# A change to a kernel

A Trainium2 kernel in Tile. Each change is traced through the code before it is run; then its result is given, and at the end why.

## The inputs

From the reference program:

~~~python
kernel_name = 'mk_xattn_ffn_d1_seqx_r8_18c863'
~~~

The reference program's inputs, by name, type and shape:

~~~text
x: float32 [8, 128, 512]
ctx_4096: float32 [8, 128, 512]
mask_1x1xSxS2_bk0: bool [1, 1, 128, 128]
L0_xattn_Wq: float32 [512, 4096]
L0_xattn_Wk: float32 [512, 1024]
L0_xattn_Wv: float32 [512, 1024]
L0_xattn_Wo: float32 [4096, 512]
L0_ffn_w1: float32 [1376, 512]
L0_ffn_w2: float32 [1376, 512]
L0_ffn_w3: float32 [512, 1376]
~~~

## The kernel

This version passes the check below.

~~~python
import math
from contextlib import ExitStack
import numpy as np
import concourse.bass as bass
import concourse.tile as tile
from concourse import mybir
from concourse.masks import make_identity
from concourse._compat import with_exitstack
F32 = mybir.dt.float32
F32R = mybir.dt.float32r
BF16 = mybir.dt.bfloat16
I32 = mybir.dt.int32
U8 = mybir.dt.uint8
AF = mybir.ActivationFunctionType
ALU = mybir.AluOpType
AX = mybir.AxisListType
P = 128
B, T, D = 8, 128, 512
NH, NKV, HD = 32, 8, 128
G = NH // NKV
H = 1376
KT = D // P
NHT = (H + P - 1) // P
EPS = 1e-5
ATTN_MULT = 0.08838834764831845
CAP = 30.0
BLK = 64
NF4 = np.array(
    [-1.0, -0.6961928009986877, -0.5250730514526367, -0.39491748809814453,
     -0.28444138169288635, -0.18477343022823334, -0.09105003625154495, 0.0,
     0.07958029955625534, 0.16093020141124725, 0.24611230194568634,
     0.33791524171829224, 0.44070982933044434, 0.5626170039176941,
     0.7229568362236023, 1.0], dtype=np.float32)
BOUNDS = (NF4[:-1] + NF4[1:]) * np.float32(0.5)
BIG = 2.0 ** 100
NEG = [i for i in range(15) if NF4[i] < 0]
POS = [i for i in range(15) if NF4[i + 1] > 0]
def tables():
    e = np.arange(0, HD, 2, dtype=np.float32)
    inv = (np.float32(1.0) / np.float32(10000.0) ** (e / np.float32(HD))).astype(np.float32)
    phase = np.arange(T, dtype=np.float32)[:, None] * inv[None, :]
    phase = np.tile(phase, (1, 2)).T
    cos, sin = np.cos(phase).astype(np.float32), np.sin(phase).astype(np.float32)
    sgn = sin.copy()
    sgn[:HD // 2] *= -1
    bias = np.array([np.nextafter(BOUNDS[i], np.float32(np.inf)) if i in NEG else -BOUNDS[i]
                     for i in range(15)] + [0], dtype=np.float32) * np.float32(BIG)
    return (np.ascontiguousarray(np.stack([cos, sgn])),
            np.ascontiguousarray(np.broadcast_to(bias, (P, 16))))
@with_exitstack
def block_kernel(ctx: ExitStack, tc: tile.TileContext, x, ctxt, mask, wq, wk, wv, wo, w1, w2, w3,
                 rope_tab, nf_bias, out):
    nc = tc.nc
    V, S, Q, E = nc.vector, nc.scalar, nc.gpsimd, nc.tensor
    cp = ctx.enter_context(tc.tile_pool(name="const", bufs=1))
    dram = ctx.enter_context(tc.tile_pool(name="dram", bufs=1, space=bass.MemoryType.DRAM))
    ps = ctx.enter_context(tc.tile_pool(name="ps", bufs=2, space=bass.MemoryType.PSUM))
    tp = ctx.enter_context(tc.tile_pool(name="tp", bufs=2))
    nf = ctx.enter_context(tc.tile_pool(name="nf", bufs=2))
    xp = ctx.enter_context(tc.tile_pool(name="xp", bufs=2))
    ctx.enter_context(tc.manual_schedule())
    def bank(tag, name):
        shape = [P, 1024 if tag == "pv" else 512]
        return ps.tile(shape, F32, tag=tag, name=name, bufs=2 if tag == "q" else 1)[:, :512]
    w12t_d = dram.tile([NHT, 2, P, 2, KT, P], F32, name="w12t_d")
    kr_d = dram.tile([NKV, 2, P, 512], F32, name="kr_d")
    v_d = dram.tile([NKV, P, B, HD], F32, name="v_d")
    dq3_d = dram.tile([P, 4 * H], F32, name="dq3_d")
    ident = cp.tile([P, P], F32, name="ident")
    make_identity(nc, ident)
    warm = bank("pv", "warm")
    for k in range(16):
        E.transpose(warm[:, k % 4 * P:(k % 4 + 1) * P], ident, ident)
    tab = cp.tile([P, 2, T], F32, name="tab")
    bias = cp.tile([P, 16], F32, name="bias")
    acc = [cp.tile([P, D], F32, name=f"acc{b}") for b in range(B)]
    def rsqrt(v, y, n, name):
        i = tp.tile([P, n], I32, tag="rs_i", name=f"i_{name}")
        t = tp.tile([P, n], F32, tag="rs_t", name=f"t_{name}")
        V.tensor_single_scalar(i, v.bitcast(I32), 1, op=ALU.logical_shift_right)
        V.tensor_scalar(y.bitcast(I32), i, -1.0, float(0x5F3759DF), ALU.mult, ALU.add)
        for _ in range(3):
            V.tensor_tensor(t, y, y, ALU.mult)
            V.scalar_tensor_tensor(t, t, -0.5, v, ALU.mult, ALU.mult)
            V.scalar_tensor_tensor(y, t, 1.5, y, ALU.add, ALU.mult)
    class LayerNorm:
        def __init__(self, bs, name):
            self.bs, self.name = list(bs), name
            self.mv = tp.tile([P, len(self.bs), 2], F32, tag="ln_mv", name=f"mv_{name}")
        def sums(self, b):
            st = tp.tile([P, 6], F32, tag="ln_st", name=f"st_{self.name}_{b}")
            V.bn_stats(st, acc[b])
            V.bn_aggr(self.mv[:, self.bs.index(b)], st)
        def finish(self):
            n = len(self.bs)
            self.y = tp.tile([P, n], F32, tag="ln_y", name=f"y_{self.name}")
            v = tp.tile([P, n], F32, tag="ln_v", name=f"v_{self.name}")
            V.tensor_single_scalar(v, self.mv[:, :, 1], EPS, op=ALU.add)
            rsqrt(v, self.y, n, self.name)
        def rows(self, b, tag="xn"):
            i = self.bs.index(b)
            xn = tp.tile([P, D], F32, tag=tag, name=f"xn_{self.name}_{b}")
            V.tensor_scalar(xn, acc[b], self.mv[:, i, 0:1], self.y[:, i:i + 1], ALU.subtract, ALU.mult)
            return xn
    def split(hi, lo, src, engine):
        S.copy(hi, src)
        engine.tensor_tensor(lo, src, hi, ALU.subtract)
    def transposed(hi, lo, src, name, tag):
        pt = bank(tag, f"pt_{name}")
        for k in range(KT):
            E.transpose(pt[:, k * P:(k + 1) * P], src[:, k * P:(k + 1) * P], ident)
        return lambda: split(hi, lo, pt.rearrange("p (k t) -> p k t", k=KT), V)
    def product(out, pairs):
        n = len(pairs)
        for i, ((ah, al), (bh, bl)) in enumerate(pairs):
            E.matmul(out, ah, bl, start=i == 0, stop=False)
            E.matmul(out, ah, bh, start=False, stop=False)
            E.matmul(out, al, bh, start=False, stop=i == n - 1)
    class Unit:
        def __init__(self, i):
            self.i, self.h, self.u = i, i if i < NHT else None, i - NHT
            self.n = 1024 if i < NHT else min(1024, 4 * H - self.u * 1024)
            self.nb = self.n // BLK
        def load(self):
            w = self.w = nf.tile([P, 1024], F32, tag="nf_w", name=f"w_{self.i}")[:, :self.n]
            if self.h is None:
                lo = self.u * 1024
                nc.sync.dma_start(w, w3.rearrange("(p e) h -> p (e h)", e=4)[:, lo:lo + self.n])
                return
            rows = slice(self.h * P, min(H, self.h * P + P))
            n = rows.stop - rows.start
            if n < P:
                Q.memset(w, 0.0)
            for j, src in enumerate((w1, w2)):
                nc.sync.dma_start(w[:n, j * D:(j + 1) * D], src[rows])
        def blocks(self, ap):
            return ap.rearrange("p (b k) -> p b k", k=BLK)
        def each(self, ap):
            return ap.unsqueeze(2).to_broadcast([P, self.nb, BLK])
        def scale(self):
            self.a = nf.tile([P, 16], F32, tag="nf_a", name=f"na_{self.i}")[:, :self.nb]
            r = self.r = nf.tile([P, 16], F32, tag="nf_r", name=f"nr_{self.i}")[:, :self.nb]
            V.tensor_reduce(self.a, self.blocks(self.w), AX.X, ALU.max, apply_absolute_value=True)
            V.tensor_single_scalar(r, self.a, 2.0 ** -126, op=ALU.max)
            V.reciprocal(r, r)
        def normalize(self):
            w = self.blocks(self.w)
            Q.tensor_tensor(w, w, self.each(self.r), ALU.mult)
        def bound(self, i):
            m = nf.tile([P, 1024], BF16, tag="nf_m", name=f"nm_{self.i}_{i}", bufs=3)[:, :self.n]
            up = i in POS
            S.activation(m, self.w, AF.Relu, bias=bias[:, i:i + 1], scale=BIG if up else -BIG)
            step = float(NF4[i + 1] - NF4[i])
            if i == NEG[-1]:
                self.c = ps.tile([P, 1024], F32, tag="c", name=f"nc_{self.i}", bufs=1)[:, :self.n]
                V.tensor_single_scalar(self.c, m, step, op=ALU.min)
            else:
                V.scalar_tensor_tensor(self.c, m, step, self.c, ALU.min,
                                       ALU.subtract if i == POS[0] else ALU.add)
        def finish(self):
            V.tensor_tensor(self.blocks(self.w), self.blocks(self.c), self.each(self.a), ALU.mult)
            if self.h is None:
                lo = self.u * 1024
                nc.sync.dma_start(dq3_d[:, lo:lo + self.n], self.w)
            else:
                fresh.extend(lambda tag, j=j: self.store(j, tag) for j in range(2))
        def store(self, j, tag):
            t = nf.tile([P, 2, KT, P], F32R, tag="nf_t", name=f"dqt_{self.h}_{j}")
            ready = transposed(t[:, 0], t[:, 1], self.w[:, j * D:(j + 1) * D], f"h{self.h}_{j}", tag)
            def later():
                ready()
                nc.sync.dma_start(w12t_d[self.h, j], t.bitcast(F32))
            stored.append(later)
    fresh, to_store, stored = [], [], []
    units = [Unit(i) for i in range(NHT + 6)]
    def quantize():
        for i, u in enumerate(units):
            for k, b in enumerate(NEG[::-1] + POS):
                u.bound(b)
                if i + 1 < len(units):
                    if k == 9 and i > 0:
                        units[i + 1].load()
                    if k == 12:
                        units[i + 1].scale()
                    if k == 13:
                        units[i + 1].normalize()
                if k == 14:
                    u.finish()
                yield
    stream = quantize()
    def pump(n):
        for _ in range(n):
            next(stream, None)
    def store(tag):
        if to_store:
            to_store.pop(0)(tag)
        to_store.extend(fresh)
        fresh.clear()
    def end_store():
        if stored:
            stored.pop()()
    def wide(name, pool=xp):
        return pool.tile([P, 2, KT, 512], F32R, tag="wide", name=name)
    wp = ctx.enter_context(tc.tile_pool(name="wp", bufs=2))
    a1 = ctx.enter_context(tc.tile_pool(name="a1", bufs=1))
    with ExitStack() as c1:
        xT = [wide(f"xT_{i}") for i in range(2)]
        cosq = a1.tile([P, T], F32, name="cosq")
        sgnq = a1.tile([P, T], F32, name="sgnq")
        mt = a1.tile([P, T], F32, name="mt")
        qr = {}
        raw_pool = []
        early = list(acc)
        def stage(src, shape, name):
            if early:
                raw = early.pop(0)
            else:
                raw = raw_pool[-1].tile([P, 512], F32, tag="raw", name=f"raw_{name}", bufs=3 if len(raw_pool) > 1 else 4)
            if len(shape) == 3:
                raw = raw.rearrange("p (k n) -> p k n", k=shape[1])
            nc.sync.dma_start(raw, src)
            return raw
        def columns(w, h, name):
            raw = stage(w[h], [P, KT, HD], name)
            t = wp.tile([P, 2, KT, HD], F32R, tag="wq", name=name, bufs=6)
            return t, lambda: split(t[:, 0], t[:, 1], raw, V if name == "wk_0" else Q)
        def rope(dst, src, cos, sgn, name, engine=None):
            hd = HD // 2
            every = lambda ap: ap.unsqueeze(1).to_broadcast([P, 4, T])
            src4 = src.rearrange("p (b t) -> p b t", t=T)
            c = tp.tile([P, 4, T], F32, tag="t1", name=f"rc_{name}")
            s = tp.tile([P, 4, T], F32, tag="t2", name=f"rs_{name}")
            S.copy(s[:hd], src4[hd:])
            S.copy(s[hd:], src4[:hd])
            V.tensor_tensor(c, src4, every(cos), ALU.mult)
            Q.tensor_tensor(s, s, every(sgn), ALU.mult)
            return lambda: (engine or Q).tensor_tensor(dst, c, s, ALU.add)
        wqt, todo = {}, {}
        def load_q(kv, g):
            wqt[kv, g], todo["q", kv, g] = columns(wq, kv * G + g, f"wq_{kv}_{g}")
        def q_proj(u, g):
            kv, half = divmod(u, 2)
            if g == 0:
                qr[u] = a1.tile([P, 4, G, T], F32, tag="qr", name=f"qr_{u}", bufs=2)
            pq = bank("q", f"pq_{u}_{g}")
            w, t = wqt[kv, g], xT[half]
            product(pq, [((w[:, 0, k], w[:, 1, k]), (t[:, 0, k], t[:, 1, k])) for k in range(KT)])
            return lambda: rope(qr[u][:, :, g, :], pq, cosq, sgnq, f"q{u}_{g}")
        with ExitStack() as c3:
            kv1 = c3.enter_context(tc.tile_pool(name="kv1", bufs=2))
            raw_pool.append(kv1)
            cT = [kv1.tile([P, KT, B * T], F32R, name=f"cT_{i}", bufs=1) for i in range(2)]
            wkt, wvt = {}, {}
            def load_c(half, k):
                cols = slice(half * 512, half * 512 + 512)
                raw = stage(ctxt[k * P:(k + 1) * P, cols], [P, 512], f"c_{half}_{k}")
                return lambda: split(cT[0][:, k, cols], cT[1][:, k, cols], raw, V)
            def load_v(j, k):
                raw = stage(wv[k * P:(k + 1) * P, j * 512:(j + 1) * 512], [P, 512], f"wv_{j}_{k}")
                if (j, k // 2) not in wvt:
                    wvt[j, k // 2] = kv1.tile([P, 2, 2, 512], F32R, tag="wv", name=f"wv_{j}_{k}", bufs=3)
                t = wvt[j, k // 2]
                return lambda: split(t[:, 0, k % 2], t[:, 1, k % 2], raw, (V, Q)[j])
            def load_k(kv, _):
                wkt[kv], later = columns(wk, kv, f"wk_{kv}")
                return later
            def load_first_q(g, _):
                load_q(0, g)
                return todo["q", 0, g]
            def k_proj(kv, half):
                cols = slice(half * 512, half * 512 + 512)
                pk = bank("q", f"pk_{kv}_{half}")
                w = wkt[kv]
                product(pk, [((w[:, 0, k], w[:, 1, k]), (cT[0][:, k, cols], cT[1][:, k, cols])) for k in range(KT)])
                def later():
                    kr = kv1.tile([P, 512], F32, tag="kr", name=f"kr_{kv}_{half}")
                    add = rope(kr.rearrange("p (b t) -> p b t", t=T), pk, tab[:, 0], tab[:, 1], f"k{kv}_{half}",
                               V if kv < 3 else Q)
                    def last():
                        add()
                        nc.sync.dma_start(kr_d[kv, half], kr)
                    return last
                return later
            def v_proj(j, b):
                own = slice(b * T, b * T + T)
                pv = bank(("pv", "wo")[b % 2], f"pvp_{j}_{b}")
                product(pv, [((cT[0][:, k, own], cT[1][:, k, own]),
                              (wvt[j, k // 2][:, 0, k % 2], wvt[j, k // 2][:, 1, k % 2])) for k in range(KT)])
                def later():
                    v = kv1.tile([P, 4, HD], F32, tag="v", name=f"v_{j}_{b}")
                    S.copy(v, pv.rearrange("p (a d) -> p a d", a=4))
                    return lambda: nc.sync.dma_start(
                        v_d[4 * j:4 * j + 4, :, b, :].rearrange("a p d -> p a d"), v)
                return later
            mk8 = a1.tile([P, T], U8, name="mk8")
            def masks():
                mf = tp.tile([P, P], F32, tag="xn", name="mf")
                V.tensor_copy(mf, mk8)
                ones = tp.tile([P, P], F32, tag="xn", name="ones")
                Q.memset(ones, 1.0)
                pm = bank("s", "pm")
                E.transpose(pm[:, :T], mf, ident)
                V.tensor_copy(mt, pm[:, :T])
                pa = bank("s", "pa")
                E.matmul(pa[:, :T], ones, mt, start=True, stop=True)
                some = tp.tile([P, T], F32, tag="t_some", name="some", bufs=1)
                V.tensor_single_scalar(some, pa[:, :T], 1.0, op=ALU.min)
                V.tensor_tensor(cosq, tab[:, 0], some, ALU.mult)
                V.tensor_tensor(sgnq, tab[:, 1], some, ALU.mult)
                V.tensor_scalar(some, some, -1.0, 1.0, ALU.mult, ALU.add)
                V.tensor_tensor(mt, mt, some, ALU.max)
            def normal(b):
                own = slice(b % 4 * T, b % 4 * T + T)
                return transposed(xT[b // 4][:, 0, :, own], xT[b // 4][:, 1, :, own], xn.pop(b), f"x{b}", "s")
            def first():
                units[0].scale()
                units[0].normalize()
            tiles = [("k", 0, 0), ("k", 1, 0), ("k", 2, 0), ("k", 0, 1), ("k", 1, 1), ("k", 2, 1),
                     ("v", 0, 0), ("v", 0, 1), ("k", 3, 0), ("v", 0, 2), ("k", 3, 1), ("v", 0, 3),
                     ("k", 4, 0), ("v", 0, 4), ("k", 4, 1), ("v", 0, 5), ("k", 5, 0), ("v", 0, 6),
                     ("k", 5, 1), ("v", 0, 7), ("k", 6, 0), ("k", 6, 1), ("k", 7, 0), ("v", 1, 0),
                     ("v", 1, 1), ("k", 7, 1)] + [("v", 1, b) for b in range(2, B)] + [("q", 0, g) for g in range(G)]
            make = {"k": k_proj, "v": v_proj, "q": q_proj}
            plan = [[] for _ in range(len(tiles) + 1)]
            def load_tab(*_):
                nc.sync.dma_start(tab, rope_tab.rearrange("c d t -> d c t"))
                return lambda: None
            load = {"t": load_tab, "k": load_k, "c": load_c, "v": load_v, "q": load_first_q}
            loads = [(-1, "k", 0, 0)] + [(-1, "c", 0, k) for k in range(KT)]
            loads += [(-1, "t", 0, 0), (-1, "k", 1, 0), (0, "k", 2, 0), (0, "c", 1, 0), (0, "c", 1, 1), (1, "c", 1, 2), (1, "c", 1, 3)]
            loads += [(2, "v", 0, 0), (2, "v", 0, 1), (3, "v", 0, 2), (3, "v", 0, 3), (5, "k", 3, 0), (9, "k", 4, 0)]
            loads += [(12, "k", 5, 0), (15, "k", 6, 0), (17, "v", 1, 0), (18, "v", 1, 1), (19, "k", 7, 0)]
            loads += [(20, "v", 1, 2), (21, "v", 1, 3)] + [(24 + 2 * g, "q", g, 0) for g in range(G)]
            ready = []
            def advance(n):
                while True:
                    while loads and (early or len(ready) < 4) and loads[0][0] < n + 7:
                        when, what, i, j = loads.pop(0)
                        ready.append((when, load[what](i, j)))
                    if not ready or ready[0][0] > n:
                        return
                    ready.pop(0)[1]()
            plan[2] += [lambda: nc.sync.dma_start(bias, nf_bias), units[0].load]
            plan[3] += [lambda: nc.sync.dma_start(mk8, mask)]
            plan[5] += [units[1].load]
            for b in range(B):
                plan[2 + b].append(lambda b=b: nc.sync.dma_start(acc[b], x[b]))
            ln = LayerNorm(range(B), "x")
            xn, turned = {}, {}
            advance(-1)
            for b in range(B):
                plan[10 + b].append(lambda b=b: ln.sums(b))
                plan[18 + 2 * b].append(lambda b=b: xn.update({b: ln.rows(b)}))
                plan[19 + 2 * b].append(lambda b=b: turned.update({b: normal(b)}))
                plan[20 + 2 * b].append(lambda b=b: turned[b]())
            plan[6].append(first)
            plan[8].append(masks)
            plan[17].append(ln.finish)
            evac, last = None, None
            for n, (what, i, j) in enumerate(tiles):
                done = evac() if evac else None
                evac = make[what](i, j)
                if last:
                    last()
                last = done
                advance(n)
                end_store()
                for f in plan[n]:
                    f()
                if n % 2 == 0 and n >= 20:
                    store("s")
                if n >= 8 and n != 17:
                    pump(1)
            last()
            evac()()
            for f in plan[len(tiles)]:
                f()
        at = c1.enter_context(tc.tile_pool(name="at", bufs=2))
        raw_pool.append(at)
        wot, krt, vt, em, aT, ad = {}, {}, {}, {}, {}, {}
        def load_o(kv, g):
            h = kv * G + g
            raw = stage(wo[h * HD:(h + 1) * HD], [P, D], f"wo_{kv}_{g}")
            t = wot[kv, g] = at.tile([P, 2, D], F32R, tag="wo", name=f"wo_{kv}_{g}", bufs=8)
            todo["o", kv, g] = lambda: split(t[:, 0], t[:, 1], raw, Q if kv else V)
        def load_kv(kv):
            for half in range(2):
                krt[kv, half] = at.tile([P, 512], F32, tag="kr", name=f"krt_{kv}_{half}", bufs=4)
                nc.sync.dma_start(krt[kv, half], kr_d[kv, half])
            vt[kv] = at.tile([P, B, HD + 1], F32, tag="v", name=f"vt_{kv}")
            nc.sync.dma_start(vt[kv][:, :, :HD], v_d[kv])
            Q.memset(vt[kv][:, :, HD:], 1.0)
        def where(i):
            u, bb = divmod(i, 4)
            return u, u // 2, (u % 2) * 4 + bb, bb
        def scores(i):
            u, kv, b, bb = where(i)
            pl = bank("s", f"pl_{i}")
            E.matmul(pl, krt[kv, u % 2][:, bb * T:(bb + 1) * T], qr[u][:, bb].rearrange("p g t -> p (g t)"),
                     start=True, stop=True)
            th = at.tile([P, 512], F32, tag="th", name=f"th_{i}", bufs=3)
            S.activation(th, pl, AF.Tanh, scale=ATTN_MULT / CAP)
            S.activation(th, th, AF.Exp, scale=CAP)
            em[i] = th.rearrange("p (g t) -> p g t", g=G)
            Q.tensor_tensor(em[i], em[i], mt.unsqueeze(1).to_broadcast([P, G, T]), ALU.mult)
        def values(i):
            u, kv, b, bb = where(i)
            ad[i] = at.tile([P, G, HD], F32, tag="ad", name=f"ad_{i}")
            pv = ps.tile([P, G, 256], F32, tag="pv", name=f"pv_{i}", bufs=1)
            for g in range(G):
                E.matmul(pv[:, g, :HD + 1], em[i][:, g], vt[kv][:, b], start=True, stop=True)
            rs = tp.tile([P, G], F32, tag="rs", name=f"rs_{i}")
            V.reciprocal(rs.unsqueeze(2), pv[:, :, HD:HD + 1])
            V.tensor_tensor(ad[i], pv[:, :, :HD], rs.unsqueeze(2).to_broadcast([P, G, HD]), ALU.mult)
        def turn(i):
            aT[i] = at.tile([P, 2, G, T], F32R, tag="aT", name=f"aT_{i}")
            transposed(aT[i][:, 0], aT[i][:, 1], ad[i].rearrange("p g d -> p (g d)"), f"a{i}", "q")()
        def project(i):
            u, kv, b, bb = where(i)
            po = bank("wo", f"po_{i}")
            product(po, [((aT[i][:, 0, g], aT[i][:, 1, g]), (wot[kv, g][:, 0], wot[kv, g][:, 1]))
                         for g in range(G)])
            V.tensor_tensor(acc[b], acc[b], po, ALU.add)
        load_kv(0)
        early.append(tp.tile([P, 512], F32, tag="xn", name="raw_wo_0"))
        for g in range(G):
            load_o(0, g)
        end_store()
        N = 2 * NKV * 4
        xT2 = {}
        def normal2(b, xn, tag):
            if b % 4 == 0:
                xT2[b // 4] = wide(f"xT2_{b // 4}")
            t = xT2[b // 4]
            own = slice(b % 4 * T, b % 4 * T + T)
            return transposed(t[:, 0, :, own], t[:, 1, :, own], xn, f"y{b}", tag)
        w12, hT, ups = {}, {}, []
        def load_w12(h):
            w12[h] = [wp.tile([P, 2, KT, P], F32R, tag="wq", name=f"w12_{h}_{j}", bufs=6) for j in range(2)]
            for j in range(2):
                nc.gpsimd.dma_start(w12[h][j], w12t_d[h, j])
        def gate_up(half, h, pool=None, between=None):
            t = xT2[half]
            pg, pu = bank("q", f"pg_{half}_{h}"), bank(("pv", "wo")[len(ups) % 2], f"pu_{half}_{h}")
            ups.append(h)
            def one(w, p):
                product(p, [((w[:, 0, k], w[:, 1, k]), (t[:, 0, k], t[:, 1, k])) for k in range(KT)])
            one(w12[h][0], pg)
            if between:
                between()
            one(w12[h][1], pu)
            if h % 4 == 0:
                shape, name = [P, min(4, NHT - h), 512], f"hT_{half}_{h}"
                if h == 0:
                    hT[half, 0] = a1.tile(shape, F32, tag="qr", name=name, bufs=2)
                else:
                    hT[half, h // 4] = pool.tile(shape, F32, tag="hT", name=name, bufs=4)
            def later():
                sg = tp.tile([P, 512], F32, tag="t1", name=f"sg_{half}_{h}")
                S.activation(sg, pg, AF.Silu)
                V.tensor_tensor(hT[half, h // 4][:, h % 4], sg, pu, ALU.mult)
            return later
        due = {0: [("o", 0, 0)], 1: [("o", 0, 1), ("o", 0, 2), ("o", 0, 3)]}
        xn = {}
        def turned(ks, tags):
            for f in [normal2(k, xn[k], tag) for k, tag in zip(ks, tags)]:
                f()
        for i in range(N):
            u, kv, b, bb = where(i)
            s8 = i % 8
            if kv + 1 < NKV:
                if s8 == 0:
                    load_kv(kv + 1)
                if s8 < 4:
                    load_q(kv + 1, s8)
                else:
                    load_o(kv + 1, s8 - 4)
                due.setdefault(i + (2 if i < 4 else 1), []).append(("q" if s8 < 4 else "o", kv + 1, s8 % 4))
            if 0 <= i - 3:
                project(i - 3)
            if i in (59, 61):
                ln = LayerNorm((i - 59, i - 58), f"y{i - 59}")
            if 59 <= i < 63:
                ln.sums(i - 59)
            store("s")
            if 0 <= i - 2 and i > 2:
                turn(i - 2)
            end_store()
            if i < 60:
                pump(1)
            later = [q_proj(u + 1, g)() for g in ({0: (0, 1), 1: (2,), 2: (3,), 3: ()}.get(i, (bb,)))
                      if u + 1 < 2 * NKV]
            if i == 2:
                turn(0)
            if 0 <= i - 1:
                values(i - 1)
            scores(i)
            for f in later:
                f()
            pump(2 if 1 < i < 58 else 1 if i < 60 else 0)
            if i in (60, 62):
                ln.finish()
                xn.update({k: ln.rows(k, ("xn", "t2")[k // 2]) for k in (i - 60, i - 59)})
            if i == 62:
                turned((0, 1), "qq")
            for k in due.pop(i, ()):
                todo[k]()
            if i >= 61:
                load_w12(i - 61)
        project(N - 3)
        turned((2,), "s")
        turn(N - 2)
        values(N - 1)
        turned((3,), "s")
        ln = LayerNorm((4, 5), "y1")
        ln.sums(4)
        ln.sums(5)
        project(N - 2)
        turn(N - 1)
        ln.finish()
        xn.update({k: ln.rows(k) for k in (4, 5)})
        ln = LayerNorm((6, 7), "y2")
        ln.sums(6)
        evac = gate_up(0, 0, between=lambda: project(N - 1))
        ln.sums(7)
        ln.finish()
        xn.update({k: ln.rows(k, "t2") for k in (6, 7)})
        evac()
        turned((4, 5), ("s", "wo"))
        evac = gate_up(0, 1)
        turned((6, 7), ("s", "pv"))
    f1 = ctx.enter_context(tc.tile_pool(name="f1", bufs=2))
    w3t, d3, hs = {}, {}, {}
    def load_w3(h):
        n = min(P, H - h * P)
        d3[h] = f1.tile([P, 4, P], F32, tag="o", name=f"d3_{h}", bufs=4)[:, :, :n]
        nc.sync.dma_start(d3[h], dq3_d.rearrange("p (e h) -> p e h", e=4)[:, :, h * P:h * P + n])
    def turn_w3(hs):
        ready = []
        both = ps.tile([P, 1024], F32, tag="c", name=f"pt3_{hs[0]}", bufs=1)
        for i, h in enumerate(hs):
            n = min(P, H - h * P)
            pool, tag, bufs = (f1, "w3t", 8) if h < 8 else (nf, "nf_t", 2) if h < 10 else (nf, "nf_w", 2)
            t = w3t[h] = pool.tile([P, 2, KT, P], F32R, tag=tag, name=f"w3t_{h}", bufs=bufs)
            pt = bank("s", f"pt3_{h}") if i == 2 else both[:, i * 512:i * 512 + 512]
            for e in range(4):
                E.transpose(pt[:n, e * P:(e + 1) * P], d3[h][:, e], ident)
            own = t.rearrange("p i k c -> p i (k c)")[:n].rearrange("p i (c e) -> p i c e", e=4)
            ready.append((own[:, 0], own[:, 1], pt[:n].rearrange("p (e c) -> p c e", e=4), V))
        for r in ready:
            split(*r)
    def split_h(b, i):
        n = min(4, NHT - 4 * i)
        t = hs[b, i] = wp.tile([P, 2, KT, P], F32R, tag="wq", name=f"hs_{b}_{i}", bufs=6)
        split(t[:, 0, :n], t[:, 1, :n], hT[b // 4, i][:, :, b % 4 * T:b % 4 * T + T], V)
    order = [(0, 2), (1, 0), (1, 1), (1, 2)] + [(half, h) for h in range(3, NHT) for half in range(2)]
    down = [(b, i) for b in range(B) for i in range(3)]
    last = len(order) - 1
    w3_at = {last - 3: (0, 1, 2), last - 2: (3, 4, 5), last - 1: (6, 7, 8), last: (9, 10)}
    for n, (half, h) in enumerate(order):
        evac()
        evac = gate_up(half, h, f1)
        if half == 1 and h + 3 < NHT:
            load_w12(h + 3)
        pump(0 if n < 1 else 4 if n % 4 == 1 else 3 if n < last - 4 else 10 ** 6)
        if n == last:
            for b, i in down[:3]:
                split_h(b, i)
        if n in w3_at:
            turn_w3(w3_at[n])
        for k in w3_at.get(n + 1, ()):
            load_w3(k)
    evac()
    for n, (b, i) in enumerate(down):
        if n + 3 < len(down):
            split_h(*down[n + 3])
        if i == 0:
            pairs = []
        for h in range(4 * i, min(NHT, 4 * i + 4)):
            m = min(P, H - h * P)
            t, s = w3t[h].rearrange("p i k c -> p i (k c)"), hs[b, i]
            pairs.append(((s[:m, 0, h % 4], s[:m, 1, h % 4]), (t[:m, 0], t[:m, 1])))
        if i == 2:
            o = f1.tile([P, D], F32, tag="o", name=f"o_{b}", bufs=4)
            parts = 2 if b == B - 1 else 1
            for j in range(parts):
                own = slice(j * D // parts, (j + 1) * D // parts)
                pd = bank("q", f"pd_{b}_{j}")
                product(pd[:, own], [(s, (th[:, own], tl[:, own])) for s, (th, tl) in pairs])
                V.tensor_tensor(o[:, own], acc[b][:, own], pd[:, own], ALU.add)
                nc.sync.dma_start(out[b][:, own], o[:, own])
_INS = ["x", "ctx_4096", "mask_1x1xSxS2_bk0", "L0_xattn_Wq", "L0_xattn_Wk", "L0_xattn_Wv",
        "L0_xattn_Wo", "L0_ffn_w1", "L0_ffn_w2", "L0_ffn_w3"]
def laid_out(name, a):
    if a.dtype == np.bool_:
        return a.reshape(a.shape[-2:])
    if name == "ctx_4096":
        return np.ascontiguousarray(a.reshape(B * T, D).T)
    if name in ("L0_xattn_Wq", "L0_xattn_Wk"):
        return np.ascontiguousarray(a.reshape(KT, P, -1, HD).transpose(2, 1, 0, 3))
    return a
def kernel(**inputs):
    import concourse.bacc as bacc
    from concourse.bass_utils import run_bass_kernel_spmd
    nc = bacc.Bacc("TRN2", target_bir_lowering=False, num_devices=1)
    arrays, args = {}, []
    for name in _INS:
        arrays[f"in_{name}"] = laid_out(name, np.ascontiguousarray(inputs[name]))
    arrays["in_rope"], arrays["in_bias"] = tables()
    for name, a in arrays.items():
        args.append(nc.dram_tensor(name, a.shape, mybir.dt.from_np(a.dtype), kind="ExternalInput").ap())
    args.append(nc.dram_tensor("out", (B, T, D), F32, kind="ExternalOutput").ap())
    with tile.TileContext(nc) as tc:
        block_kernel(tc, *args)
    r = run_bass_kernel_spmd(nc, [arrays], core_ids=[0])
    return r.results[0]["out"]
~~~

## The check

Each version is built for the chip and then run in the instruction-level simulator with its race detector on. The run must end, and the outputs must be finite and agree with the reference within bounds. A version can fail by a data race, a semaphore race, a deadlock, NaN or inf, wrong values, a read of memory that it has not written, or a refusal by the build. The simulator fills memory that was never written with NaN and refuses most reads of bytes that still belong to an earlier tile. Tile gives a tile its slot at its first write; tiles of one tag take their slots in the order in which the code first writes them, while other ready work may be reordered; a deadlock over slots is found when the kernel is built. The race detector takes semaphore waits and drains, with what follows from them, as order. Queue order serves between TensorE's matmuls and transposes, except in the row-tile case below; on another engine it does not order a compute instruction's write after an earlier compute instruction's read, whatever the distance. It also counts as data races, when nothing orders them, two engines on one PSUM bank and 32-partition quadrant, reads included; two matmuls from different row tiles of one tiling mode into one bank and quadrant; and two Pool instructions in which different Q7 cores both read or both write the same 16 partitions, the cores being counted from each operand's start partition. A wait on an engine's compute instruction covers its earlier compute instructions. Most reads of SBUF or PSUM bytes last written under another tensor's name are refused, padding included.

## Change 1, to the kernel above

~~~diff
--- before.py
+++ after.py
@@ -48,7 +48,7 @@
     return (np.ascontiguousarray(np.stack([cos, sgn])),
             np.ascontiguousarray(np.broadcast_to(bias, (P, 16))))
 @with_exitstack
-def block_kernel(ctx: ExitStack, tc: tile.TileContext, x, ctxt, mask, wq, wk, wv, wo, w1, w2, w3,
+def block_kernel(ctx: ExitStack, tc: tile.TileContext, x, ctxt, mask, wq, wk, wv, wo, w1, w2, w3, w12t,
                  rope_tab, nf_bias, out):
     nc = tc.nc
     V, S, Q, E = nc.vector, nc.scalar, nc.gpsimd, nc.tensor
@@ -65,6 +65,7 @@
     w12t_d = dram.tile([NHT, 2, P, 2, KT, P], F32, name="w12t_d")
     kr_d = dram.tile([NKV, 2, P, 512], F32, name="kr_d")
     v_d = dram.tile([NKV, P, B, HD], F32, name="v_d")
+    scale_d = dram.tile([2, 2, 8, NHT * P], F32, name="scale_d")
     dq3_d = dram.tile([P, 4 * H], F32, name="dq3_d")
     ident = cp.tile([P, P], F32, name="ident")
     make_identity(nc, ident)
@@ -116,72 +117,123 @@
             E.matmul(out, ah, bl, start=i == 0, stop=False)
             E.matmul(out, ah, bh, start=False, stop=False)
             E.matmul(out, al, bh, start=False, stop=i == n - 1)
+    def scales(a, r, w):
+        V.tensor_reduce(a, blocks(w), AX.X, ALU.max, apply_absolute_value=True)
+        V.tensor_single_scalar(r, a, 2.0 ** -126, op=ALU.max)
+        V.reciprocal(r, r)
+    def blocks(ap):
+        return ap.rearrange("p (b k) -> p b k", k=BLK)
     class Unit:
-        def __init__(self, i):
-            self.i, self.h, self.u = i, i if i < NHT else None, i - NHT
-            self.n = 1024 if i < NHT else min(1024, 4 * H - self.u * 1024)
-            self.nb = self.n // BLK
-        def load(self):
-            w = self.w = nf.tile([P, 1024], F32, tag="nf_w", name=f"w_{self.i}")[:, :self.n]
-            if self.h is None:
-                lo = self.u * 1024
-                nc.sync.dma_start(w, w3.rearrange("(p e) h -> p (e h)", e=4)[:, lo:lo + self.n])
-                return
-            rows = slice(self.h * P, min(H, self.h * P + P))
-            n = rows.stop - rows.start
-            if n < P:
-                Q.memset(w, 0.0)
-            for j, src in enumerate((w1, w2)):
-                nc.sync.dma_start(w[:n, j * D:(j + 1) * D], src[rows])
-        def blocks(self, ap):
-            return ap.rearrange("p (b k) -> p b k", k=BLK)
-        def each(self, ap):
-            return ap.unsqueeze(2).to_broadcast([P, self.nb, BLK])
-        def scale(self):
-            self.a = nf.tile([P, 16], F32, tag="nf_a", name=f"na_{self.i}")[:, :self.nb]
-            r = self.r = nf.tile([P, 16], F32, tag="nf_r", name=f"nr_{self.i}")[:, :self.nb]
-            V.tensor_reduce(self.a, self.blocks(self.w), AX.X, ALU.max, apply_absolute_value=True)
-            V.tensor_single_scalar(r, self.a, 2.0 ** -126, op=ALU.max)
-            V.reciprocal(r, r)
-        def normalize(self):
-            w = self.blocks(self.w)
-            Q.tensor_tensor(w, w, self.each(self.r), ALU.mult)
+        def tile(self, tag, name, dtype=F32, bufs=2):
+            return nf.tile([P, 1024], dtype, tag=tag, name=f"{name}_{self.name}", bufs=bufs)[:, :self.n]
         def bound(self, i):
-            m = nf.tile([P, 1024], BF16, tag="nf_m", name=f"nm_{self.i}_{i}", bufs=3)[:, :self.n]
+            m = self.tile("nf_m", f"nm_{i}", BF16, 3)
             up = i in POS
             S.activation(m, self.w, AF.Relu, bias=bias[:, i:i + 1], scale=BIG if up else -BIG)
             step = float(NF4[i + 1] - NF4[i])
             if i == NEG[-1]:
-                self.c = ps.tile([P, 1024], F32, tag="c", name=f"nc_{self.i}", bufs=1)[:, :self.n]
+                self.c = ps.tile([P, 1024], F32, tag="c", name=f"nc_{self.name}", bufs=1)[:, :self.n]
                 V.tensor_single_scalar(self.c, m, step, op=ALU.min)
             else:
                 V.scalar_tensor_tensor(self.c, m, step, self.c, ALU.min,
                                        ALU.subtract if i == POS[0] else ALU.add)
+    class Down(Unit):
+        def __init__(self, u):
+            self.name, self.cols = f"w3_{u}", slice(u * 1024, min(4 * H, u * 1024 + 1024))
+            self.n = self.cols.stop - self.cols.start
+        def load(self):
+            self.w = self.tile("nf_w", "w")
+            nc.sync.dma_start(self.w, w3.rearrange("(p e) h -> p (e h)", e=4)[:, self.cols])
+        def normalize(self):
+            self.a, r = (nf.tile([P, 16], F32, tag=f"nf_{t}", name=f"n{t}_{self.name}")[:, :self.n // BLK]
+                         for t in "ar")
+            scales(self.a, r, self.w)
+            Q.tensor_tensor(blocks(self.w), blocks(self.w), r.unsqueeze(2).to_broadcast([P, self.n // BLK, BLK]),
+                            ALU.mult)
+        def begin(self):
+            pass
         def finish(self):
-            V.tensor_tensor(self.blocks(self.w), self.blocks(self.c), self.each(self.a), ALU.mult)
-            if self.h is None:
-                lo = self.u * 1024
-                nc.sync.dma_start(dq3_d[:, lo:lo + self.n], self.w)
-            else:
-                fresh.extend(lambda tag, j=j: self.store(j, tag) for j in range(2))
-        def store(self, j, tag):
-            t = nf.tile([P, 2, KT, P], F32R, tag="nf_t", name=f"dqt_{self.h}_{j}")
-            ready = transposed(t[:, 0], t[:, 1], self.w[:, j * D:(j + 1) * D], f"h{self.h}_{j}", tag)
+            V.tensor_tensor(blocks(self.w), blocks(self.c), self.a.unsqueeze(2).to_broadcast([P, self.n // BLK, BLK]),
+                            ALU.mult)
+            nc.sync.dma_start(dq3_d[:, self.cols], self.w)
+    class Up(Unit):
+        def __init__(self, j, i):
+            self.name, self.j, self.i = f"w{j + 1}_{i}", j, i
+            self.rows = slice(256 * i, min(NHT * P, 256 * i + 256))
+            self.r = self.rows.stop - self.rows.start
+            self.n = KT * self.r
+        def scale(self, t):
+            s = self.tile("nf_s", f"s{t}")
+            for half in range(2):
+                src = scale_d[t, self.j, half::2, self.rows]
+                nc.sync.dma_start(s[half * BLK:(half + 1) * BLK].rearrange("p (k h) -> p k h", k=KT),
+                                  src.unsqueeze(0).to_broadcast([BLK, KT, self.r]))
+            return s
+        def load(self):
+            self.w = self.tile("nf_w", "w")
+            own = slice(self.rows.start, min(H, self.rows.stop))
+            if own != self.rows:
+                Q.memset(self.w, 0.0)
+            nc.sync.dma_start(self.w.rearrange("p (k h) -> p k h", k=KT)[:, :, :own.stop - own.start],
+                              w12t[self.j].rearrange("k p h -> p k h")[:, :, own])
+            self.s = self.scale(1)
+        def normalize(self):
+            Q.tensor_tensor(self.w, self.w, self.s, ALU.mult)
+        def begin(self):
+            self.s = self.scale(0)
+        def finish(self):
+            V.tensor_tensor(self.w, self.c, self.s, ALU.mult)
+            for h in range(self.rows.start // P, self.rows.stop // P):
+                fresh.append(lambda h=h: self.store(h))
+        def store(self, h):
+            t = nf.tile([P, 2, KT, P], F32R, tag="nf_t", name=f"dqt_{h}_{self.j}")
+            own = slice(h * P - self.rows.start, h * P - self.rows.start + P)
+            split(t[:, 0], t[:, 1], self.w.rearrange("p (k h) -> p k h", k=KT)[:, :, own], Q)
+            nc.sync.dma_start(w12t_d[h, self.j], t.bitcast(F32))
+            kept.add((h, self.j))
+    class Scales:
+        def __init__(self, h):
+            self.h = h
+        def load(self):
+            self.w = nf.tile([P, 2 * D], F32, tag="nf_t", name=f"ws_{self.h}")
+            rows = slice(self.h * P, min(H, self.h * P + P))
+            n = rows.stop - rows.start
+            if n < P:
+                Q.memset(self.w, 0.0)
+            for j, w in enumerate((w1, w2)):
+                nc.sync.dma_start(self.w[:n, j * D:(j + 1) * D], w[rows])
+        def find(self):
+            self.s = nf.tile([P, 2, 16], F32, tag="nf_ar", name=f"ar_{self.h}")
+            scales(self.s[:, 0], self.s[:, 1], self.w)
+            fresh.append(self.turn)
+        def turn(self):
+            pt = bank("s", f"pt_ar_{self.h}")[:2 * 16, :P]
+            E.transpose(pt, self.s.rearrange("p t b -> p (t b)"), ident)
             def later():
-                ready()
-                nc.sync.dma_start(w12t_d[self.h, j], t.bitcast(F32))
+                t = nf.tile([2 * 16, P], F32, tag="nf_st", name=f"art_{self.h}")
+                S.copy(t, pt)
+                nc.sync.dma_start(scale_d.rearrange("t j b h -> (t j b) h")[:, self.h * P:(self.h + 1) * P], t)
             stored.append(later)
-    fresh, to_store, stored = [], [], []
-    units = [Unit(i) for i in range(NHT + 6)]
+    fresh, to_store, stored, kept = [], [], [], set()
+    downs = [Down(u) for u in range(6)]
+    units = downs + [Up(j, i) for i in range((NHT + 1) // 2) for j in range(2)]
+    both = [Scales(h) for h in range(NHT)]
     def quantize():
         for i, u in enumerate(units):
             for k, b in enumerate(NEG[::-1] + POS):
                 u.bound(b)
+                if i < len(downs):
+                    mine = both[2 * i:2 * i + 2]
+                    for n, s in enumerate(mine):
+                        if k == 1 + 6 * n:
+                            s.load()
+                        if k == 6 + 6 * n:
+                            s.find()
+                if k == 2:
+                    u.begin()
                 if i + 1 < len(units):
-                    if k == 9 and i > 0:
+                    if k == 8 and i > 0:
                         units[i + 1].load()
-                    if k == 12:
-                        units[i + 1].scale()
                     if k == 13:
                         units[i + 1].normalize()
                 if k == 14:
@@ -191,9 +243,9 @@
     def pump(n):
         for _ in range(n):
             next(stream, None)
-    def store(tag):
+    def store():
         if to_store:
-            to_store.pop(0)(tag)
+            to_store.pop(0)()
         to_store.extend(fresh)
         fresh.clear()
     def end_store():
@@ -312,9 +364,6 @@
             def normal(b):
                 own = slice(b % 4 * T, b % 4 * T + T)
                 return transposed(xT[b // 4][:, 0, :, own], xT[b // 4][:, 1, :, own], xn.pop(b), f"x{b}", "s")
-            def first():
-                units[0].scale()
-                units[0].normalize()
             tiles = [("k", 0, 0), ("k", 1, 0), ("k", 2, 0), ("k", 0, 1), ("k", 1, 1), ("k", 2, 1),
                      ("v", 0, 0), ("v", 0, 1), ("k", 3, 0), ("v", 0, 2), ("k", 3, 1), ("v", 0, 3),
                      ("k", 4, 0), ("v", 0, 4), ("k", 4, 1), ("v", 0, 5), ("k", 5, 0), ("v", 0, 6),
@@ -353,7 +402,7 @@
                 plan[18 + 2 * b].append(lambda b=b: xn.update({b: ln.rows(b)}))
                 plan[19 + 2 * b].append(lambda b=b: turned.update({b: normal(b)}))
                 plan[20 + 2 * b].append(lambda b=b: turned[b]())
-            plan[6].append(first)
+            plan[6].append(units[0].normalize)
             plan[8].append(masks)
             plan[17].append(ln.finish)
             evac, last = None, None
@@ -367,10 +416,10 @@
                 end_store()
                 for f in plan[n]:
                     f()
-                if n % 2 == 0 and n >= 20:
-                    store("s")
+                if n % 2 == 0 and n > 8:
+                    store()
                 if n >= 8 and n != 17:
-                    pump(1)
+                    pump(2 if n in (10, 14, 24, 28) else 1)
             last()
             evac()()
             for f in plan[len(tiles)]:
@@ -436,6 +485,7 @@
             return transposed(t[:, 0, :, own], t[:, 1, :, own], xn, f"y{b}", tag)
         w12, hT, ups = {}, {}, []
         def load_w12(h):
+            assert {(h, 0), (h, 1)} <= kept
             w12[h] = [wp.tile([P, 2, KT, P], F32R, tag="wq", name=f"w12_{h}_{j}", bufs=6) for j in range(2)]
             for j in range(2):
                 nc.gpsimd.dma_start(w12[h][j], w12t_d[h, j])
@@ -482,7 +532,7 @@
                 ln = LayerNorm((i - 59, i - 58), f"y{i - 59}")
             if 59 <= i < 63:
                 ln.sums(i - 59)
-            store("s")
+            store()
             if 0 <= i - 2 and i > 2:
                 turn(i - 2)
             end_store()
@@ -497,7 +547,7 @@
             scores(i)
             for f in later:
                 f()
-            pump(2 if 1 < i < 58 else 1 if i < 60 else 0)
+            pump(2 if 1 < i < 59 else 1 if i < 60 else 0)
             if i in (60, 62):
                 ln.finish()
                 xn.update({k: ln.rows(k, ("xn", "t2")[k // 2]) for k in (i - 60, i - 59)})
@@ -556,13 +606,16 @@
     order = [(0, 2), (1, 0), (1, 1), (1, 2)] + [(half, h) for h in range(3, NHT) for half in range(2)]
     down = [(b, i) for b in range(B) for i in range(3)]
     last = len(order) - 1
+    w12_at = {1: 3, 2: 4, 5: 5, 7: 6, 9: 7, 11: 8, 13: 9, 16: 10}
     w3_at = {last - 3: (0, 1, 2), last - 2: (3, 4, 5), last - 1: (6, 7, 8), last: (9, 10)}
     for n, (half, h) in enumerate(order):
         evac()
         evac = gate_up(half, h, f1)
-        if half == 1 and h + 3 < NHT:
-            load_w12(h + 3)
-        pump(0 if n < 1 else 4 if n % 4 == 1 else 3 if n < last - 4 else 10 ** 6)
+        pump(0 if n < 1 else 4 if n < last - 4 else 10 ** 6)
+        for _ in range(2):
+            store()
+        if n in w12_at:
+            load_w12(w12_at[n])
         if n == last:
             for b, i in down[:3]:
                 split_h(b, i)
@@ -606,6 +659,7 @@
     arrays, args = {}, []
     for name in _INS:
         arrays[f"in_{name}"] = laid_out(name, np.ascontiguousarray(inputs[name]))
+    arrays["in_w12t"] = np.ascontiguousarray(np.stack([np.asarray(inputs[f"L0_ffn_w{j}"]).T.reshape(KT, P, H) for j in (1, 2)]))
     arrays["in_rope"], arrays["in_bias"] = tables()
     for name, a in arrays.items():
         args.append(nc.dram_tensor(name, a.shape, mybir.dt.from_np(a.dtype), kind="ExternalInput").ap())
~~~

### Trace

1. Hunks in order.
- Signature: `w12t` after `w3`. DRAM: new `scale_d` [2, 2, 8, 1408].
- `Unit` splits into `Down` (w3), `Up` (w1/w2 from the pre-transposed input) and `Scales`. New tags in `nf`: `nf_s` (4 KiB), `nf_ar` (128 B), `nf_st` (512 B), two slots each. `ws_*` joins `nf_t`; `pt_ar_*` uses PSUM tag `s`.
- `quantize`: `Scales` load at k 1 and 7, find at 6 and 12; `begin` at 2; next load at 8; normalize at 13.
- `store()` loses its tag. The prologue calls it on even n > 8, with double pumps at n 10, 14, 24, 28.
- `load_w12` asserts `kept`. Attention pumps 3 steps up to i = 58. The tail pumps 4, stores twice, and loads by `w12_at`.
- Host: `in_w12t` added.

2. Arguments. `arrays` holds ten `_INS`, then `in_w12t`, `in_rope`, `in_bias`, then out. The signature ends `w3, w12t, rope_tab, nf_bias, out`, so they match. `.T.reshape(KT, P, H)` gives element [k, p, h] = w[h, 128k+p], which is the layout the removed PE transposes produced.

3. SBUF, bytes per partition, small tiles rounded to 32.
- const: 512+1024+64+16384 = 17984.
- tp: xn, t1, t2 12288, t_some 512, seven small tags 512 = 13312.
- nf: nf_w 8192, nf_m 6144, nf_t 8192, a and r 256, nf_s 8192, nf_ar 256, nf_st 1024 = 32256.
- xp 32768; wp 24576; a1 1536+16384+128 = 18048.
- The largest phase pool is `at`: raw 6144, wo 32768, kr 8192, v 2·4128 = 8256, th 6144, ad 4096, aT 8192 = 73792. `kv1` and `f1` are 73728 each.
- Total 212736. The Trainium skill's SBUF page gives 224 KiB active less 16 KiB of scratch, about 208 KiB = 212992. It fits, with at most 256 bytes left. Any small builder constants are not printed, so this stays a residual risk.

4. PSUM: q 2 banks, s 1, wo 1, pv 2, c 2 = 8, unchanged. `pt_ar` is [32, 128] inside one bank.

5. Do the scales land where `Up` reads them? `ar` is [P, 2, 16] with block index 8j+b, so its transpose has row 16t+8j+b, equal to `"t j b h -> (t j b) h"`. `Up` partition p in chunk k is column 128k+p, block 2k + p//64. `half::2` selects blocks 2k+half for partitions 64·half onward. The broadcast source is [64, 4, r] and the destination matches it. For i = 5, r = 128, n = 512, and both halves fill all 128 partitions of `s`.

6. Padding: `ws_10` is memset, then 96 rows are loaded. For the rest a = 0 and r = 2^126, finite. The last `Up` memsets all of w and loads 96 columns per k, so 0·2^126 = 0, and the final product with a = 0 is 0. All 32 rows of each 128-column block of `scale_d` are written, so no NaN is read.

7. Steps: step s is unit s//15, k = s%15. The prologue gives 28−1+4 = 31 steps; i = 0 and 1 add 2 each (35); i = 2..58 add 171 (206); i = 59 adds 2 (208). Total need is 18·15 = 270. The tail runs n = 1..14 at 4 (264), and n = 15 drains the last 6.

8. Are `scale_d` blocks written before they are read? Finds fall at steps 6, 12, 21, 27, 36, ..., 81. Step 6 runs at n = 13, moves at the n = 14 store, turns at n = 16 and is evacuated at n = 17. Step 81 runs at i = 17, turns at i = 19. The first `Up` load is step 83, at i = 18, and needs only h 0 and 1, turned at n = 16 and 22. The blocks for h = 10 are read first at step 233. Closed; Tile supplies the DRAM waits.

9. Could `nf_ar` with two slots deadlock? `ar_2` is first written at step 21 (n = 27), and `ar_0` was turned at n = 16. `ar_3` comes at n = 32, with `ar_1` turned at n = 22. `ar_4` comes at i = 2, with `ar_2` turned at n = 30. Later finds are 6 or 9 steps apart, and a turn follows within two store calls. Closed.

10. Could tag `s`, one bank, deadlock? `normal(b)` writes it at n = 19+2b (odd) and `turned[b]()` reads it at even n in `plan`, before that n's `store()`. `pt_ar` is then read by `end_store()` at the next odd n, before `plan`. `masks` is at n = 8, and stores begin at 10. The n = 34 turn, if any, is evacuated at 35. In attention, `store(); ... turn (tag q); end_store()` precedes `scores`. Closed.

11. Could `nf_w`, two slots, block at `units[i + 1].load()` at k = 8? It reuses unit i−1, whose two stores must already be issued: three `store()` calls (move, pop, pop) within the nine steps after finish. At three steps per call, a finish at position a, b or c of an iteration sees its third call before k = 8 in every case. For position a: k 0,1; move; 2,3,4; pop; 5,6,7; pop; 8.

12. The same in the tail. Unit 13 finishes at step 209 (n = 1); pops come at n = 1 and 2, and load 218 runs at n = 3. Unit 14 finishes at 224 (n = 5); pops at 5 and 6, load 233 at n = 7. Unit 15 finishes at 239 (n = 8); pops at 8 and 9, load 248 at n = 11. Units 16 and 17 store h = 10 at n = 12 and 15. Closed.

13. `nf_s`: the order is s1_U (k 8 of U−1), s0_U (k 2), s1_{U+1} (k 8), s0_{U+1}. s0_{U+1} needs one free slot, and s0_U is last read before it, in `finish` at k 14. s1_{U+1} needs one too, and s1_U is last read before it, at k 13 of U−1. `nf_t`: each `ws` is read out before the next load, and each `dqt` is stored at once; `w3t_8` comes at n = 18, after the last store at 15.

14. `kept` and `wq`: loads 3..10 come at n = 1, 2, 5, 7, 9, 11, 13, 16. h = 8 is complete at n = 8, h = 9 at n = 9, h = 10 at n = 15, so the asserts hold. Slots need `gate_up(1, h-3)`, issued at n = 1, 2, 3, 5, 7, 9, 11, 13: each no later than its load. Uses come at n = 4, 6, 8, 10, 12, 14, 16, 18, all after the load.

15. Legality: `split(..., Q)` and the Pool multiply use SBUF only. `finish` has one PSUM input, `c`. The DMAs touch SBUF and DRAM only. The new Pool operands start at partition 0, so the cores agree. The fp32 transpose keeps the scales exact; the Skill says transposes are written uncast. The multiplications keep their order, so bucket choices do not move.

16. Weighing: no fault was found. The riskiest new access is the `nf_w` reload at k = 8, closed by the store counts of steps 11 and 12; next is the small SBUF margin of step 3. The forecast is that the version passes.

Verdict before the run: it passes the check (chance of passing: 80 in 100).

### Result

The version passed the check.

## Why change 1 passed

A near version produced NaN or inf:

~~~text
NonfiniteError: w12t_d_74 has 131072 nan elements, 100%
~~~

From that version to this one:

~~~diff
--- before.py
+++ after.py
@@ -215,5 +215,4 @@
                 nc.sync.dma_start(scale_d.rearrange("t j b h -> (t j b) h")[:, self.h * P:(self.h + 1) * P], t)
             stored.append(later)
-    pumped=[]
     fresh, to_store, stored, kept = [], [], [], set()
     downs = [Down(u) for u in range(6)]
@@ -245,5 +244,4 @@
         for _ in range(n):
             next(stream, None)
-            pumped.append(0) if len(pumped)<270 else 0
     def store():
         if to_store:
@@ -422,5 +420,5 @@
                     store()
                 if n >= 8 and n != 17:
-                    pump(2 if n in (10, 14, 24, 28, 30) else 1)
+                    pump(2 if n in (10, 14, 24, 28) else 1)
             last()
             evac()()
@@ -488,5 +486,5 @@
         w12, hT, ups = {}, {}, []
         def load_w12(h):
-            print('LOADW', h, {(h, 0), (h, 1)} <= kept, len(pumped), sorted(kept)[-3:])
+            assert {(h, 0), (h, 1)} <= kept
             w12[h] = [wp.tile([P, 2, KT, P], F32R, tag="wq", name=f"w12_{h}_{j}", bufs=6) for j in range(2)]
             for j in range(2):
@@ -609,10 +607,10 @@
     down = [(b, i) for b in range(B) for i in range(3)]
     last = len(order) - 1
-    w12_at = {1: 3, 2: 4, 5: 5, 7: 6, 9: 7, 11: 8, 13: 9, 15: 10}
+    w12_at = {1: 3, 2: 4, 5: 5, 7: 6, 9: 7, 11: 8, 13: 9, 16: 10}
     w3_at = {last - 3: (0, 1, 2), last - 2: (3, 4, 5), last - 1: (6, 7, 8), last: (9, 10)}
     for n, (half, h) in enumerate(order):
         evac()
         evac = gate_up(half, h, f1)
-        pump(0 if n < 1 else 4 if n % 2 == 1 else 3 if n < last - 4 else 10 ** 6)
+        pump(0 if n < 1 else 4 if n < last - 4 else 10 ** 6)
         for _ in range(2):
             store()
~~~

The weak point is program order between `kept.add((h, self.j))` and `load_w12`. A load traced before its store's DMA reads `w12t_d` unwritten, since Tile can only order it after writes already traced.

This version makes 208 quantize steps before the tail and 4 at each of n = 1 to 14, 264 in all. n = 15 drains the last 6, so unit 17 finishes there. The two `store()` calls move and pop (10, 1), and `16: 10` loads it afterwards. `assert {(h, 0), (h, 1)} <= kept` guards every load.

The near version had one more prologue double pump (n = 30), giving 209. Its tail ran 4 on odd n and 3 on even n: 32 + 21 = 53 steps through n = 15, 262 in all. Step 269, which finishes unit 17, came only at n = 16, yet `15: 10` loaded at n = 15. Only a `print` stood where the assert is now. (10, 0) was already stored at n = 13, so exactly one block was unwritten: 128·2·4·128 = 131072 elements, the message's count, 100% NaN. The message names no index, so block (10, 1) is likely, by this count. The rule comes from the code's order and the check's NaN fill.

On a chip. No chip run of this version is shown, and a pass in the simulator leaves that open.

The trace in hindsight. The forecast was right. Step 14 decided it: "h = 10 at n = 15" against the load at n = 16, resting on the counts of steps 7 and 12 (208, 264, 270), which recount correctly. That is the place where the near version broke, though step 16 ranked the `nf_w` reload as riskier. The pass settles for the build the small SBUF margin of step 3 (212736 of about 208 KiB), which rested on unprinted builder constants, and the slot orders of steps 9 to 13. Step 8's "Tile supplies the DRAM waits" relied on the builder; the race-free pass supports it for this program.

To carry over. When a DRAM scratch block is written from a pumped generator and read by a separately scheduled load, count the steps to each block's traced store and compare with the load's place, the last block above all.
